# A change to a kernel

A Trainium2 kernel in raw Bass. Each change is traced through the code before it is run; then its result is given, and at the end why.

## The inputs

From the reference program:

~~~python
kernel_name = 'mk_adaln_ffn_d2_seqx_r4_6e4a70'
~~~

The reference program's inputs, by name, type and shape:

~~~text
x: float32 [64, 64, 256]
cond_512: float32 [64, 128]
L0_cond_weight: float32 [256, 256]
L0_cond_bias: float32 [256]
L0_cond_affine_w: float32 [256, 128]
L0_cond_affine_b: float32 [256]
L0_ffn_w1: float32 [1024, 256]
L0_ffn_conv_w: float32 [1024, 1, 3]
L0_ffn_conv_b: float32 [1024]
L0_ffn_w2: float32 [256, 1024]
L1_cond_W_dec: float32 [128, 7710]
L1_cond_b_dec: float32 [7710]
L1_cond_V: float32 [30, 256]
L1_ffn_W_fc: float32 [1024, 256]
L1_ffn_ln_w: float32 [1024]
L1_ffn_ln_b: float32 [1024]
L1_ffn_W_proj: float32 [256, 1024]
~~~

## The kernel

This version passes the check below. Parts that the changes do not touch are left out, as marked.

~~~python
from contextlib import ExitStack
import concourse.bass as bass
from concourse import mybir
F32 = mybir.dt.float32
F32R = mybir.dt.float32r
BF16 = mybir.dt.bfloat16
ALU = mybir.AluOpType
ACT = mybir.ActivationFunctionType
AX_X = mybir.AxisListType.X
P = 128
ROUND = 12582912.0
def adaln_ffn_program(
    nc: bass.Bass,
    x: bass.AP,
    x_t: bass.AP,
    cond_t: bass.AP,
    style_w: bass.AP,
    style_b: bass.AP,
    mod_w: bass.AP,
    mod_bias: bass.AP,
    w1_t: bass.AP,
    conv_w: bass.AP,
# ... lines 23 to 34 left out
):
    TOKENS, C = x.shape
    BATCHES = cond_t.shape[1]
    SEQ = TOKENS // BATCHES
    HID = w1_t.shape[2]
    RANK = dec_b.shape[2]
    CK = C // P
    HC = HID // P
    GT = 512
    GROUPS = TOKENS // GT
    GB = GT // SEQ
    TT = GT // P
    KP = 32
    WN = HID * C
    UNITS = CK * KP // 8
    GAIN = float(P) ** -0.5
    POOL_MUL = 4
    DVE_MUL = HC - POOL_MUL
    FIRST_LOOP = 2
    LAST_LOOP = GROUPS - 2
    with ExitStack() as ctx:
        def sb(name, shape, dt=F32):
            return ctx.enter_context(nc.sbuf_tensor(name, shape, dt))
        def pb(name, shape):
            return ctx.enter_context(nc.psum_tensor(name, shape, F32))
        def sem(name):
            return ctx.enter_context(nc.semaphore(name))
# ... lines 62 to 72 left out
        w2q = sb("w2q", [P, HC, C], BF16)
# ... lines 74 to 112 left out
        square = sb("square", [P, 4, GT])
# ... lines 114 to 153 left out
        demod_ready = sem("demod_ready")
# ... lines 155 to 163 left out
        xq_lo_ready = sem("xq_lo_ready")
# ... lines 165 to 173 left out
        scale_ready = sem("scale_ready")
# ... lines 175 to 180 left out
        x1t_psum = sem("x1t_psum")
        x1t_ready = sem("x1t_ready")
        u_taken = sem("u_taken")
        z_psum = sem("z_psum")
        z_high = sem("z_high")
        z_split = sem("z_split")
        f_psum = sem("f_psum")
        gelu_done = sem("gelu_done")
        square_done = sem("square_done")
        square_added = sem("square_added")
        proj_psum = sem("proj_psum")
        ln_step = sem("ln_step")
        rstd_ready = sem("rstd_ready")
        def wait_past(eng, s, n):
            if not isinstance(n, int) or n > 0:
                eng.wait_ge(s, n)
        def num(g):
            j, s = g
            return s if isinstance(j, int) and j == 0 else 2 * j + s
        def half_of(g):
            j, s = g
            return s // 2 if isinstance(j, int) and j == 0 else j + s // 2
        def schedule(eng, step):
            for i in range(-1, FIRST_LOOP):
                step(0, i)
            with eng.Fori(FIRST_LOOP // 2, LAST_LOOP // 2) as j:
                step(j, 0)
                step(j, 1)
            for i in range(LAST_LOOP, GROUPS + 2):
                step(0, i)
        def stages(j, s):
            def at(d):
                if isinstance(j, int) and not 0 <= s + d < GROUPS:
                    return None
                return (j, s + d)
            return at(2), at(1), at(0), at(-1), at(-2)
        block = ctx.enter_context(nc.Block())
        @block.sync
        def _(sp):
# ... lines 220 to 226 left out
            sp.dma_start(raw["w1"], w1_t.rearrange("p a b -> p (a b)")).then_inc(ld_w["w1"], 16)
            sp.dma_start(raw["w2"], w2_t.rearrange("p a b -> p (a b)")).then_inc(ld_w["w2"], 16)
            sp.dma_start(convw_s[:, :, :], conv_w).then_inc(ld_conv, 16)
            sp.dma_start(convb_s[:, :], conv_b).then_inc(ld_conv, 16)
            sp.dma_start(xt_in[:, 1, :, :], x_t[:, :, GT:2 * GT]).then_inc(ld_xt[1], 16)
            sp.dma_start(raw["fc"], fc_t.rearrange("p a b -> p (a b)")).then_inc(ld_w["fc"], 16)
            sp.dma_start(raw["proj"], proj_t.rearrange("p a b -> p (a b)")).then_inc(ld_w["proj"], 16)
            sp.dma_start(decw_s, dec_w).then_inc(ld_dec, 16)
# ... lines 235 to 256 left out
            with sp.Fori(0, GROUPS // 2 - 2) as j:
                for s in range(2):
                    load_xt((j, s + 4))
                    store((j, s))
            with sp.Fori(GROUPS // 2 - 2, GROUPS // 2) as j:
                for s in range(2):
                    store((j, s))
            sp.wait_ge(stored, 16 * GROUPS)
        @block.gpsimd
        def _(pool):
            nc.gpsimd.memset(ident[:, :], 0.0).then_inc(consts_ready, 1)
            nc.gpsimd.memset(ones[:, :], 1.0).then_inc(consts_ready, 1)
            nc.gpsimd.memset(minus_half[:, :], -0.5).then_inc(consts_ready, 1)
            nc.gpsimd.memset(u_all[:, :, :, RANK:KP], 0.0).then_inc(consts_ready, 1)
            nc.gpsimd.memset(wst[:, :, C:C + 1], 1.0).then_inc(consts_ready, 1)
            nc.gpsimd.memset(wst[:, :, C + 1:C + 2], -1.0).then_inc(consts_ready, 1)
            pool.wait_ge(consts_ready, 6)
            nc.gpsimd.affine_select(out=ident[:, :], in_=ident[:, :], compare_op=ALU.not_equal, fill=1.0,
                                    base=0, pattern=[[-1, P]], channel_multiplier=1).then_inc(consts_ready, 1)
            def modulate(g):
                n = num(g)
                pool.wait_ge(ld_xt[g[1] % 2], 16 * (half_of(g) + 1))
                pool.wait_ge(setup_dve, 2)
                wait_past(pool, y_psum, 2 * n)
                for k in range(CK):
                    nc.gpsimd.tensor_tensor(
                        xm[:, k, :].rearrange("p (b t) -> p b t", b=GB),
                        xt_in[:, g[1] % 2, k, :].rearrange("p (b t) -> p b t", b=GB),
                        style[:, k, bass.ds(n * GB, GB)].unsqueeze(2).broadcast_to([P, GB, SEQ]),
                        ALU.mult).then_inc(xm_ready, 1)
                pool.wait_ge(setup_dve, 5)
                nc.gpsimd.tensor_copy(
                    sel[:, :].rearrange("p (b t) -> p b t", b=GB),
                    ident2[:, bass.ds(n * GB, GB)].bitcast(F32).unsqueeze(2).broadcast_to([P, GB, SEQ])).then_inc(sel_ready, 1)
            def quantise_proj():
                w = raw["proj"]
                pool.wait_ge(wscale_step, 5 + 4 * 3 + 3)
                nc.gpsimd.tensor_scalar(w, w, wstat[:, 3, 2:3], ROUND, ALU.mult, ALU.add).then_inc(proj_quant, 1)
                pool.wait_ge(proj_quant, 1)
                nc.gpsimd.tensor_scalar(w, w, -ROUND, 1.0, ALU.add, ALU.mult).then_inc(proj_quant, 1)
                pool.wait_ge(proj_quant, 2)
                nc.gpsimd.tensor_scalar(w, w, 1.0, -1.0, ALU.min, ALU.max).then_inc(proj_quant, 1)
                pool.wait_ge(proj_quant, 3)
                pool.wait_ge(ld_ln, 48)
                for c in range(HC):
                    nc.gpsimd.tensor_scalar(wst[:, c, 0:C], w[:, c * C:(c + 1) * C], lnw_s[:, c:c + 1], 0.0,
                                            ALU.mult, ALU.add).then_inc(proj_quant, 1)
            def inverse_root(g, t):
                pool.wait_ge(ln_step, 3 * (TT * num(g) + t) + 3)
                nc.gpsimd.tensor_tensor(rstd[:, t:t + 1], ln_stat[:, t, 4:5], minus_half[:, :], ALU.pow)\
                  .then_inc(rstd_ready, 1)
            def add_squares(g, chunks):
                n = num(g)
                total = square_sum[:, g[1] % 2, :]
                for c in chunks:
                    pool.wait_ge(square_done, HC * n + c + 1)
                    if c == 1:
                        nc.gpsimd.tensor_tensor(total, square[:, 0, :], square[:, 1, :], ALU.add)\
                          .then_inc(square_added, 1)
                    else:
                        pool.wait_ge(square_added, (HC - 1) * n + c - 1)
                        nc.gpsimd.tensor_tensor(total, total, square[:, c % 4, :], ALU.add)\
                          .then_inc(square_added, 1)
            def keep_x1(g):
                n = num(g)
                pool.wait_ge(l1_tables, 2)
                for t in range(TT):
                    pool.wait_ge(x1_ready, TT * n + t + 1)
                    nc.gpsimd.tensor_tensor(xs[:, bass.ds(n * TT * C + t * C, C)], x1[:, t, :], lnb_proj[:, :],
                                            ALU.add).then_inc(x1_kept, 1)
            def scale_hidden(g):
                n = num(g)
                pool.wait_ge(scale_ready, n + 1)
                for c in range(DVE_MUL, HC):
                    nc.gpsimd.tensor_tensor(hid[:, c, :], hid[:, c, :], scale_b[:, :], ALU.mult).then_inc(mul_pool, 1)
            def step(j, s):
                a2, a, b, d, e = stages(j, s)
                if a2 is not None:
                    modulate(a2)
                if isinstance(j, int) and s == 0:
                    quantise_proj()
                if d is not None:
                    keep_x1(d)
                if e is not None:
                    inverse_root(e, 0)
                if b is not None:
                    scale_hidden(b)
                if e is not None:
                    inverse_root(e, 1)
                if d is not None:
                    add_squares(d, range(1, 3))
                if e is not None:
                    inverse_root(e, 2)
                if d is not None:
                    add_squares(d, range(3, HC - 2))
                if e is not None:
                    inverse_root(e, 3)
                if d is not None:
                    add_squares(d, range(HC - 2, HC))
            modulate((0, 0))
            schedule(pool, step)
        @block.scalar
        def _(act):
            act.wait_ge(setup_dve, 4)
            nc.scalar.activation(demod_b[:, 0, 0:C], demod_b[:, 1, 0:C], ACT.Sqrt).then_inc(setup_act, 1)
            def weight_sum(n, name):
                act.wait_ge(ld_w[name], 16)
                nc.scalar.activation(hq[:, 0:4, :].rearrange("p a b -> p (a b)"), raw[name], ACT.Abs,
                                     accum_out=wsum[:, n:n + 1]).then_inc(wsum_ready, 1)
                act.wait_ge(wsum_ready, n + 1)
            def centre_tap(n, c):
                act.wait_ge(h_psum, HC * n + c + 1)
                wait_past(act, hq_ready, HC // 2 * n)
                act.wait_ge(ld_conv, 32)
                nc.scalar.activation(hid[:, c, :], hbank[c % 4][:, :], ACT.Identity, bias=convb_s[:, c:c + 1],
                                     scale=convw_s[:, c, 1:2]).then_inc(tap1_done, 1)
            def silu(n, c):
                act.wait_ge(conv_done, HC * n + c + 1)
                nc.scalar.activation(hid[:, c, :], hid[:, c, :], ACT.Silu).then_inc(silu_done, 1)
            def take_demod(g, u):
                n = num(g)
                act.wait_ge(demod_psum, 2 * n + u + 1)
                wait_past(act, y_scaled, 2 * n)
                if isinstance(n, int) and n == 0:
                    act.wait_ge(setup_dve, 12)
                nc.scalar.activation(demod_b[:, u, :], gbank[0][:, :], ACT.Copy).then_inc(demod_ready, 1)
            def gelu_chunk(g, c):
                n, p = num(g), g[1] % 2
                act.wait_ge(f_psum, HC * n + c + 1)
                if c == 0:
                    act.wait_ge(l1_tables, 2)
                nc.scalar.activation(gelu[:, p, c, :], hbank[c % 4][:, :], ACT.Gelu).then_inc(gelu_done, 1)
            def square_chunk(g, c):
                n, p = num(g), g[1] % 2
                act.wait_ge(gelu_done, HC * n + c + 1)
                if c >= 4:
                    act.wait_ge(square_added, (HC - 1) * n + max(c - 4, 1))
                else:
                    wait_past(act, square_added, (HC - 1) * n)
                nc.scalar.activation(square[:, c % 4, :], gelu[:, p, c, :], ACT.Square).then_inc(square_done, 1)
            def gelus(g, chunks):
                for c in chunks:
                    gelu_chunk(g, c)
                    if c > chunks[0]:
                        square_chunk(g, c - 1)
                square_chunk(g, chunks[-1])
            def take_x1t(g):
                n = num(g)
                for k in range(CK):
                    act.wait_ge(x1t_psum, 2 * n + k + 1)
                    wait_past(act, z_psum, n)
                    nc.scalar.activation(x1_t[:, k, :], gbank[k][:, :], ACT.Copy).then_inc(x1t_ready, 1)
            def high_z(g):
                n = num(g)
                act.wait_ge(z_psum, n + 1)
                wait_past(act, f_psum, HC * n)
                nc.scalar.activation(z_parts[:, :], gbank[1][:, :], ACT.Copy).then_inc(z_high, 1)
            def take_u(g):
                n = num(g)
                act.wait_ge(u_copied, UNITS)
                wait_past(act, z_psum, n)
                for k in range(CK):
                    nc.scalar.activation(
# ... lines 420 to 422 left out
            def take_scale(g):
                n = num(g)
                act.wait_ge(scale_psum, n + 1)
                wait_past(act, hq_ready, HC // 2 * n)
                nc.scalar.activation(scale_b[:, :], gbank[0][:, :], ACT.Copy).then_inc(scale_ready, 1)
            def high_xq(g):
                n = num(g)
                for k in range(CK):
                    act.wait_ge(xqt_psum, 2 * n + k + 1)
                    wait_past(act, h_psum, HC * n)
                    nc.scalar.activation(xq_hi[:, k, :], gbank[k][:, :], ACT.Copy).then_inc(xq_hi_ready, 1)
            def step(j, s):
                _, a, b, d, e = stages(j, s)
                setup = s if isinstance(j, int) else None
                if setup == 0:
                    act.wait_ge(wquant_step, 6)
                for c in range(HC):
                    if b is not None:
                        centre_tap(num(b), c)
                        if c >= 2:
                            silu(num(b), c - 2)
                    if c in (1, 3) and a is not None:
                        take_demod(a, c // 2)
                if b is not None:
                    silu(num(b), HC - 2)
                    silu(num(b), HC - 1)
                if setup == -1:
                    weight_sum(2, "fc")
                    weight_sum(3, "proj")
                if d is not None:
                    take_x1t(d)
                    high_z(d)
                if b is not None:
                    take_scale(b)
                if d is not None:
                    gelus(d, range(0, HC // 2))
                if a is not None:
                    high_xq(a)
                if d is not None:
                    gelus(d, range(HC // 2, HC))
                if b is not None:
                    take_u(b)
            weight_sum(0, "w1")
            weight_sum(1, "w2")
            schedule(act, step)
        @block.vector
        def _(dve):
# ... lines 470 to 507 left out
            dve.wait_ge(wscale_step, 5)
            def weight_scale(n):
                done = 5 + 4 * n
                dve.wait_ge(wtotal_ready, n + 1)
                nc.vector.tensor_scalar(wstat[:, n, 0:1], pbank[n % 2][:, 0:1], 1.0 / WN, None, ALU.mult)\
                  .then_inc(wscale_step, 1)
                dve.wait_ge(wscale_step, done + 1)
                if n < 2:
                    nc.vector.tensor_scalar(wstat[:, n, 1:2], wstat[:, n, 0:1], 1e-5, None, ALU.max)\
                      .then_inc(wscale_step, 1)
                else:
                    nc.vector.tensor_scalar(wstat[:, n, 1:2], wstat[:, n, 0:1], 1e-6, None, ALU.add)\
                      .then_inc(wscale_step, 1)
                dve.wait_ge(wscale_step, done + 2)
                nc.vector.reciprocal(wstat[:, n, 2:3], wstat[:, n, 1:2]).then_inc(wscale_step, 1)
                dve.wait_ge(wscale_step, done + 3)
                nc.vector.reciprocal(wstat[:, n, 3:4], wstat[:, n, 2:3]).then_inc(wscale_step, 1)
                dve.wait_ge(wscale_step, done + 4)
            def ternary(n, name, to):
                w = raw[name]
                nc.vector.tensor_scalar(w, w, wstat[:, n, 2:3], ROUND, ALU.mult, ALU.add).then_inc(wquant_step, 1)
                dve.wait_ge(wquant_step, 3 * n + 1)
                nc.vector.tensor_scalar(w, w, -ROUND, 1.0, ALU.add, ALU.min).then_inc(wquant_step, 1)
                dve.wait_ge(wquant_step, 3 * n + 2)
                nc.vector.tensor_scalar(to, w, -1.0, None, ALU.max).then_inc(wquant_step, 1)
            def decoder_unit(unit):
                k, r = divmod(unit, KP // 8)
                r *= 8
                m = min(8, RANK - r)
                dve.wait_ge(ld_dec, 64)
                dve.wait_ge(u_ready, unit + 1)
                nc.vector.tensor_tensor(
                    u_all[:, k, :, r:r + m].rearrange("p b r -> p r b"),
                    pbank[unit % 2][:, 0:m * BATCHES].rearrange("p (r b) -> p r b", r=m),
                    decb_s[:, k, r:r + m].unsqueeze(2).broadcast_to([P, m, BATCHES]),
                    ALU.add).then_inc(u_copied, 1)
            def decoder_last():
                dve.wait_ge(u_ready, UNITS + 1)
                nc.vector.tensor_tensor(u_last, pbank[0][:, 0:P], declb_s, ALU.add).then_inc(u_last_step, 1)
                dve.wait_ge(u_last_step, 1)
                nc.vector.tensor_copy(u_last_parts[:, :], u_last).then_inc(u_last_step, 1)
                dve.wait_ge(u_last_step, 2)
                nc.vector.tensor_tensor(u_last_parts[64:128, :], u_last[64:128, :],
                                        u_last_parts[64:128, :].bitcast(F32), ALU.subtract)\
                  .then_inc(u_last_step, 1)
            def combined_weight():
                for m in range(2):
                    cols = slice(m * GT, (m + 1) * GT)
                    dve.wait_ge(g_ready, m + 1)
                    nc.vector.tensor_copy(g_parts[:, cols], pbank[m][:, :]).then_inc(wquant_step, 1)
                    dve.wait_ge(wquant_step, 9 + 3 * m + 1)
                    for q in (1, 3):
                        rows = slice(q * KP, q * KP + KP)
                        nc.vector.tensor_tensor(g_parts[rows, cols], pbank[m][rows, :],
                                                g_parts[rows, cols].bitcast(F32), ALU.subtract)\
                          .then_inc(wquant_step, 1)
            def norm_tables():
                dve.wait_ge(lnsum_ready, 1)
                nc.vector.tensor_scalar(wst_mean[:, :], pbank[0][:, 0:C], -1.0 / HID, None, ALU.mult)\
                  .then_inc(l1_tables, 1)
                nc.vector.tensor_copy(lnb_proj[:, :], pbank[0][:, C:2 * C]).then_inc(l1_tables, 1)
                dve.wait_ge(l1_tables, 1)
                nc.vector.tensor_tensor(wst[:, :, 0:C], wst[:, :, 0:C],
                                        wst_mean[:, :].unsqueeze(1).broadcast_to([P, HC, C]), ALU.add)\
                  .then_inc(pbank_free, 2)
            def demodulate(g, u):
                n = num(g)
                dve.wait_ge(y_psum, 2 * n + u + 1)
                dve.wait_ge(demod_ready, 2 * n + u + 1)
                wait_past(dve, xqt_psum, 2 * n)
                nc.vector.tensor_tensor(y[:, 2 * u:2 * u + 2, :].rearrange("p t c -> p (t c)"), gbank[1][:, :],
                                        demod_b[:, u, :], ALU.mult).then_inc(y_scaled, 1)
            def clip(g):
                n = num(g)
                dve.wait_ge(y_scaled, 2 * n + 2)
                nc.vector.tensor_scalar(y[:, :, :], y[:, :, :], 256.0, -256.0, ALU.min, ALU.max)\
                  .then_inc(y_clipped, 1)
                dve.wait_ge(y_clipped, n + 1)
                nc.vector.tensor_reduce(y_stat[:, 0, :], y[:, :, :], AX_X, ALU.max,
                                        apply_absolute_value=True).then_inc(y_maxed, 1)
            def quantise(g):
                n = num(g)
                dve.wait_ge(y_maxed, n + 1)
                nc.vector.tensor_scalar(y_stat[:, 1, :], y_stat[:, 0, :], 1e-5, None, ALU.max).then_inc(y_scale, 1)
                dve.wait_ge(y_scale, 5 * n + 1)
                nc.vector.reciprocal(y_stat[:, 2, :], y_stat[:, 1, :]).then_inc(y_scale, 1)
                dve.wait_ge(y_scale, 5 * n + 2)
                nc.vector.tensor_scalar(y_stat[:, 3, :], y_stat[:, 2, :], 127.0, None, ALU.mult).then_inc(y_scale, 1)
                dve.wait_ge(y_scale, 5 * n + 3)
                nc.vector.reciprocal(y_stat[:, 4, :], y_stat[:, 3, :]).then_inc(y_scale, 1)
                for t in range(TT):
                    nc.vector.tensor_scalar(y[:, t, :], y[:, t, :], y_stat[:, 3, t:t + 1], ROUND, ALU.mult,
                                            ALU.add).then_inc(y_rounded, 1)
                    if t == 0:
                        dve.wait_ge(y_scale, 5 * n + 4)
                        nc.vector.tensor_scalar(y_back[:, :], y_stat[:, 4, :], wstat[:, 0, 3:4], None, ALU.mult)\
                          .then_inc(y_scale, 1)
                dve.wait_ge(y_scale, 5 * n + 5)
                for t in range(TT):
                    dve.wait_ge(y_rounded, TT * n + t + 1)
                    nc.vector.tensor_scalar(y[:, t, :], y[:, t, :], -ROUND, y_back[:, t:t + 1], ALU.add,
                                            ALU.mult).then_inc(xq_ready, 1)
            def low_parts(g):
                n = num(g)
                for k in range(CK):
                    dve.wait_ge(xq_hi_ready, 2 * n + k + 1)
                    wait_past(dve, h_psum, HC * n)
                    nc.vector.tensor_tensor(xq_lo[:, k, :], gbank[k][:, :], xq_hi[:, k, :].bitcast(F32),
                                            ALU.subtract).then_inc(xq_lo_ready, 1)
            def tap0(n, c):
                dve.wait_ge(tap1_done, HC * n + c + 1)
# ... lines 619 to 629 left out
            def hidden_max(g):
                n = num(g)
                dve.wait_ge(silu_done, HC * n + HC)
                wait_past(dve, max_t_psum, n)
                nc.vector.tensor_reduce(hid_max[:, :], hid[:, :, :].rearrange("p c t -> p t c"), AX_X, ALU.max,
                                        apply_absolute_value=True).then_inc(hid_maxed, 1)
            def hidden_scale(g):
# ... lines 637 to 639 left out
                nc.vector.tensor_reduce(h_stat[:, 0, :], gbank[0][:, :].rearrange("p (t q) -> p t q", t=TT), AX_X,
                                        ALU.max).then_inc(h_scale, 1)
                dve.wait_ge(h_scale, 6 * n + 1)
                nc.vector.tensor_scalar(h_stat[:, 1, :], h_stat[:, 0, :], 1e-5, None, ALU.max).then_inc(h_scale, 1)
                dve.wait_ge(h_scale, 6 * n + 2)
                nc.vector.reciprocal(h_stat[:, 2, :], h_stat[:, 1, :]).then_inc(h_scale, 1)
# ... lines 646 to 652 left out
            def hidden_quantise(g):
                n = num(g)
                def rounded(c):
# ... lines 656 to 659 left out
                    nc.vector.tensor_scalar(hq[:, c:c + 2, :], hid[:, c:c + 2, :], ROUND, -ROUND, ALU.add, ALU.add)\
                      .then_inc(hq_ready, 1)
                dve.wait_ge(scale_ready, n + 1)
                wait_past(dve, w2_psum, 2 * n)
                for c in range(0, DVE_MUL, 2):
# ... lines 665 to 669 left out
            def residual(g, u):
                n = num(g)
                dve.wait_ge(h_scale, 6 * n + 6)
                dve.wait_ge(ld_x, 16 * GROUPS)
                for t in range(2 * u, 2 * u + 2):
                    dve.wait_ge(w2_psum, 2 * n + u + 1)
                    wait_past(dve, x1t_psum, 2 * n)
                    wait_past(dve, x1_kept, TT * n)
                    nc.vector.scalar_tensor_tensor(
                        out=x1[:, t, :], in0=gbank[t // 2][:, (t % 2) * C:(t % 2 + 1) * C], scalar=h_back[:, t:t + 1],
                        in1=xs[:, bass.ds(n * TT * C + t * C, C)], op0=ALU.mult, op1=ALU.add).then_inc(x1_ready, 1)
            def split_z(g):
                n = num(g)
                dve.wait_ge(z_high, n + 1)
                nc.vector.tensor_tensor(z_parts[64:128, :], gbank[1][64:128, :], z_parts[64:128, :].bitcast(F32),
                                        ALU.subtract).then_inc(z_split, 1)
            def ln_tile(g, t):
                n = num(g)
                at = 3 * (TT * n + t)
                dve.wait_ge(proj_psum, TT * n + t + 1)
                nc.vector.tensor_scalar(ln_stat[:, t, 0:3], pbank[t % 2][:, C:C + 3], 1.0 / HID, None, ALU.mult)\
                  .then_inc(ln_step, 1)
                dve.wait_ge(ln_step, at + 1)
                nc.vector.scalar_tensor_tensor(out=ln_stat[:, t, 3:4], in0=ln_stat[:, t, 0:1],
                                               scalar=ln_stat[:, t, 1:2], in1=ln_stat[:, t, 2:3], op0=ALU.mult,
                                               op1=ALU.add).then_inc(ln_step, 1)
                dve.wait_ge(ln_step, at + 2)
                nc.vector.tensor_scalar(ln_stat[:, t, 4:5], ln_stat[:, t, 3:4], 0.0, 1e-5, ALU.max, ALU.add)\
                  .then_inc(ln_step, 1)
            def finish_tile(g, t):
                n = num(g)
                dve.wait_ge(rstd_ready, TT * n + t + 1)
                dve.wait_ge(x1_kept, TT * n + t + 1)
                xo = xs[:, bass.ds(n * TT * C + t * C, C)]
                nc.vector.scalar_tensor_tensor(out=xo, in0=pbank[t % 2][:, 0:C], scalar=rstd[:, t:t + 1], in1=xo,
                                               op0=ALU.mult, op1=ALU.add)\
                  .then_inc(pbank_free, 1)
            def conv(g, chunks):
                n = num(g)
                for c in chunks:
# ... lines 710 to 714 left out
            def step(j, s):
                _, a, b, d, e = stages(j, s)
                setup = s if isinstance(j, int) else None
                if setup == 0:
                    weight_scale(2)
                    weight_scale(3)
                for c in range(HC):
                    if b is not None:
                        conv(b, [c])
                    if setup == 0:
                        decoder_unit(c)
                    if c in (1, 3) and a is not None:
                        demodulate(a, c // 2)
                    if c in (5, 6) and d is not None:
                        residual(d, c - 5)
                if a is not None:
                    clip(a)
                if setup == 0:
                    decoder_last()
                    ternary(2, "fc", raw["fc"])
                if b is not None:
                    hidden_max(b)
                if e is not None:
                    ln_tile(e, 0)
                    finish_tile(e, 0)
                if b is not None:
                    hidden_scale(b)
                if d is not None:
                    split_z(d)
                if e is not None:
                    ln_tile(e, 1)
                if a is not None:
                    quantise(a)
                if e is not None:
                    finish_tile(e, 1)
                if setup == 0:
                    combined_weight()
                if b is not None:
                    hidden_quantise(b)
                if setup == -1:
                    weight_scale(1)
                    ternary(1, "w2", w2q[:, :, :].rearrange("p a b -> p (a b)"))
                if e is not None:
                    ln_tile(e, 2)
                if a is not None:
                    low_parts(a)
                if setup == 0:
                    norm_tables()
                if e is not None:
                    finish_tile(e, 2)
                    ln_tile(e, 3)
                    finish_tile(e, 3)
            weight_scale(0)
            ternary(0, "w1", w1q[:, :, :].rearrange("p a b -> p (a b)"))
            schedule(dve, step)
        @block.tensor
        def _(pe):
# ... lines 772 to 784 left out
            mm.then_inc(setup_pe, 1)
            def weight_total(n):
                pe.wait_ge(wsum_ready, n + 1)
                pe.wait_ge(consts_ready, 7)
                if n >= 2:
                    pe.wait_ge(wscale_step, 5 + 4 * (n - 2) + 1)
                nc.tensor.matmul(pbank[n % 2][:, 0:1], ones[:, :], wsum[:, n:n + 1], start=True, stop=True)\
                  .then_inc(wtotal_ready, 1)
            def decoder_unit(unit):
                k, r = divmod(unit, KP // 8)
                r *= 8
                pe.wait_ge(ld_dec, 64)
                if unit < 2:
                    pe.wait_ge(wscale_step, 5 + 4 * (2 + unit) + 1)
                else:
                    pe.wait_ge(u_copied, unit - 1)
                for q in range(min(8, RANK - r)):
                    mm = nc.tensor.matmul(pbank[unit % 2][:, q * BATCHES:(q + 1) * BATCHES],
                                          decw_s[:, r + q, k * P:(k + 1) * P], cond_s[:, 0:BATCHES],
                                          start=True, stop=True)
                mm.then_inc(u_ready, 1)
            def decoder_last():
                pe.wait_ge(u_copied, UNITS - 1)
                nc.tensor.matmul(pbank[0][:, 0:P], cond_s[:, :], declw_s, start=True, stop=True)\
                  .then_inc(u_ready, 1)
            def combined_weight():
                pe.wait_ge(ld_ln, 48)
                pe.wait_ge(wquant_step, 9)
                pe.wait_ge(u_copied, UNITS)
                pe.wait_ge(u_last_step, 1)
                w = raw["fc"].rearrange("p (k n) -> p k n", k=CK)
                for m in range(2):
                    for k in range(CK):
                        mm = nc.tensor.matmul(pbank[m][:, :], v_s[:, k, :], w[:, k, m * GT:(m + 1) * GT],
                                              start=(k == 0), stop=(k == CK - 1))
                    mm.then_inc(g_ready, 1)
            def norm_tables():
                pe.wait_ge(wquant_step, 15)
                pe.wait_ge(proj_quant, 3 + HC)
                for c in range(HC):
                    nc.tensor.matmul(pbank[0][:, 0:C], ones[:, :], wst[:, c, 0:C], start=(c == 0), stop=(c == HC - 1))
                for c in range(HC):
                    mm = nc.tensor.matmul(pbank[0][:, C:2 * C], lnb_s[:, c:c + 1].broadcast_to([P, P]),
                                          raw["proj"][:, c * C:(c + 1) * C], start=(c == 0), stop=(c == HC - 1))
                mm.then_inc(lnsum_ready, 1)
            def modulated(g, u):
                n = num(g)
                pe.wait_ge(sel_ready, n + 1)
                if isinstance(n, int) and n == 0:
                    pe.wait_ge(setup_dve, 12)
                if u == 0:
                    wait_past(pe, xq_lo_ready, 2 * n)
                else:
                    pe.wait_ge(demod_ready, 2 * n + 1)
                for h in range(2):
                    t = 2 * u + h
                    pick = sel[:, t * P:(t + 1) * P]
                    mm = nc.tensor.matmul(gbank[0][:, h * C:(h + 1) * C], pick, demod_parts[:, :],
                                          start=True, stop=True)
                mm.then_inc(demod_psum, 1)
                pe.wait_ge(xm_ready, CK * n + CK)
                if u == 1:
                    pe.wait_ge(y_scaled, 2 * n + 1)
                for h in range(2):
                    t = 2 * u + h
                    pick = sel[:, t * P:(t + 1) * P]
                    o = gbank[1][:, h * C:(h + 1) * C]
                    for k in range(CK):
                        nc.tensor.matmul(o, xm[:, k, t * P:(t + 1) * P], modw_s[:, k, :], start=(k == 0),
                                         stop=False)
                    mm = nc.tensor.matmul(o, pick, bias_parts[:, :], start=False, stop=True)
                mm.then_inc(y_psum, 1)
            def transpose_xq(g):
                n = num(g)
                pe.wait_ge(xq_ready, TT * n + TT)
                for k in range(CK):
                    if k == 0:
                        wait_past(pe, demod_ready, 2 * n + 2)
                        wait_past(pe, scale_ready, n)
                    else:
                        pe.wait_ge(y_scaled, 2 * n + 2)
                        wait_past(pe, z_split, n - 1)
                    for t in range(TT):
                        mm = nc.tensor.transpose(gbank[k][:, t * P:(t + 1) * P], y[:, t, k * P:(k + 1) * P],
                                                 ident[:, :])
                    mm.then_inc(xqt_psum, 1)
            def hidden(g, c, after_gelu):
                n = num(g)
                if c == 0:
                    pe.wait_ge(xq_lo_ready, 2 * n + 2)
                    if isinstance(n, int) and n == 0:
                        pe.wait_ge(wquant_step, 3)
# ... lines 877 to 884 left out
                    mm = nc.tensor.matmul(hbank[c % 4][:, :], w1q[:, k, c * P:(c + 1) * P], q[:, k, :],
                                          start=(m == 0), stop=(m == len(parts) - 1))
                mm.then_inc(h_psum, 1)
            def transpose_max(g):
                n = num(g)
                pe.wait_ge(hid_maxed, n + 1)
                wait_past(pe, x1t_ready, 2 * n)
                if isinstance(n, int) and n == 0:
                    pe.wait_ge(demod_ready, 4)
                for t in range(TT):
                    mm = nc.tensor.transpose(gbank[0][:, t * P:(t + 1) * P], hid_max[:, t * P:(t + 1) * P],
                                             ident[:, :])
                mm.then_inc(max_t_psum, 1)
            def spread_scale(g):
                n = num(g)
# ... lines 900 to 904 left out
            def second(g, u):
                n = num(g)
                if u == 0:
                    if isinstance(n, int) and n == 0:
                        pe.wait_ge(wquant_step, 6)
                    pe.wait_ge(hq_ready, HC // 2 * (n + 1))
                if not isinstance(n, int) or n + 2 < GROUPS:
                    pe.wait_ge(y_scaled if u else demod_ready, 2 * (n + 2) + 2)
                elif n + 1 < GROUPS:
                    pe.wait_ge(xq_lo_ready, 2 * (n + 1) + 2)
                else:
                    pe.wait_ge(z_split if u else scale_ready, n if u else n + 1)
                for h in range(2):
                    t = 2 * u + h
                    for c in range(HC):
                        mm = nc.tensor.matmul(gbank[u][:, h * C:(h + 1) * C], hq[:, c, t * P:(t + 1) * P],
                                              w2q[:, c, :], start=(c == 0), stop=(c == HC - 1))
                mm.then_inc(w2_psum, 1)
            def transpose_x1(g):
# ... lines 924 to 930 left out
            def low_rank(g):
                n = num(g)
                pe.wait_ge(x1t_ready, 2 * n + 2)
                pe.wait_ge(u_taken, 2 * n + 2)
                if isinstance(n, int) and n == 0:
# ... lines 936 to 945 left out
                mm.then_inc(z_psum, 1)
            def fc(g, chunks, after_conv):
                n = num(g)
                if isinstance(n, int) and n == 0:
                    pe.wait_ge(wquant_step, 15)
                for c in chunks:
                    if c == 0:
                        pe.wait_ge(z_split, n + 1)
                    if c >= 4:
                        pe.wait_ge(gelu_done, HC * n + c - 3)
                    elif after_conv:
                        pe.wait_ge(conv_done, HC * (n + 1) + c + 5)
                    else:
                        wait_past(pe, gelu_done, HC * (n - 1) + c + 5)
                        wait_past(pe, conv_done, HC * n + c + 5)
                    nc.tensor.matmul(hbank[c % 4][:, :], g_parts[:, c * P:(c + 1) * P], z_parts[:, :], start=True,
                                     stop=True).then_inc(f_psum, 1)
            def project(g, t, chunks):
                n, p = num(g), g[1] % 2
                pj = pbank[t % 2]
                for c in chunks:
                    if c == 0:
                        pe.wait_ge(gelu_done, HC * n + HC)
                        pe.wait_ge(pbank_free, TT * n + t + 1)
                    nc.tensor.matmul(pj[:, 0:C + 2], gelu[:, p, c, t * P:(t + 1) * P], wst[:, c, :],
                                     start=(c == 0), stop=(c == HC - 1))
                if HC - 1 in chunks:
                    pe.wait_ge(square_added, (HC - 1) * n + HC - 1)
                    nc.tensor.matmul(pj[:, C + 2:C + 3], square_sum[:, p, t * P:(t + 1) * P], ones[:, 0:1], start=True,
                                     stop=True).then_inc(proj_psum, 1)
            def step(j, s):
                _, a, b, d, e = stages(j, s)
                setup = s if isinstance(j, int) else None
                place = [0]
                def fill(n):
                    if e is not None:
                        for m in range(place[0], place[0] + n):
                            project(e, m // HC, [m % HC])
                    place[0] += n
                for c in range(HC):
                    if b is not None:
                        hidden(b, c, not isinstance(j, int) or s >= 2)
                    if setup == 0:
                        decoder_unit(c)
                    if c in (1, 3) and a is not None:
                        modulated(a, c // 2)
                    if c in (4, 5) and d is not None:
                        second(d, c - 4)
                fill(5)
                if d is not None:
                    transpose_x1(d)
                fill(4)
                if setup == 0:
                    decoder_last()
                if d is not None:
                    low_rank(d)
                fill(2)
                if b is not None:
                    transpose_max(b)
                fill(4)
                if b is not None:
                    spread_scale(b)
                for c in range(4):
                    if d is not None:
                        fc(d, [c], b is not None)
                    fill(2)
                if setup == 0:
                    combined_weight()
                if a is not None:
                    transpose_xq(a)
                if setup == 0:
                    norm_tables()
                if setup == -1:
                    weight_total(2)
                    weight_total(3)
                for c in range(4, HC):
                    if d is not None:
                        fc(d, [c], b is not None)
                    fill(2)
                fill(TT * HC - place[0])
            weight_total(0)
            weight_total(1)
            schedule(pe, step)
def _layout(i):
    import numpy as np
# ... lines 1031 to 1039 left out
    def quarters(a):
# ... lines 1041 to 1043 left out
        return np.ascontiguousarray(np.tile(padded, (1,) * (a.ndim - 1) + (4,)))
# ... lines 1045 to 1068 left out
def kernel(**inputs):
# ... lines 1070 to 1075 left out
    for name, a in _layout(inputs).items():
        arrays[f"in_{name}"] = a
        args[name] = nc.dram_tensor(f"in_{name}", a.shape, _mybir.dt.from_np(a.dtype), kind="ExternalInput").ap()
    shape = _np.asarray(inputs["x"]).shape
    args["out"] = nc.dram_tensor("out", (shape[0] * shape[1], shape[2]), F32, kind="ExternalOutput").ap()
# ... lines 1081 to 1084 left out
~~~

## The check

Each version is built for the chip and then run in the instruction-level simulator with its race detector on. The run must end, and the outputs must be finite and agree with the reference within bounds. A version can fail by a data race, a semaphore race, a deadlock, NaN or inf, wrong values, a read of memory that it has not written, or a refusal by the build. The simulator fills memory that was never written with NaN and refuses most reads of bytes that still belong to an earlier tile. The race detector takes semaphore waits and drains, with what follows from them, as order. Queue order serves between TensorE's matmuls and transposes, except in the row-tile case below; on another engine it does not order a compute instruction's write after an earlier compute instruction's read, whatever the distance. It also counts as data races, when nothing orders them, two engines on one PSUM bank and 32-partition quadrant, reads included; two matmuls from different row tiles of one tiling mode into one bank and quadrant; and two Pool instructions in which different Q7 cores both read or both write the same 16 partitions, the cores being counted from each operand's start partition. A wait on an engine's compute instruction covers its earlier compute instructions. Most reads of SBUF or PSUM bytes last written under another tensor's name are refused, padding included.

## Change 1, to the kernel above

~~~diff
--- before.py
+++ after.py
@@ -187,7 +187,7 @@
         f_psum = sem("f_psum")
         gelu_done = sem("gelu_done")
         square_done = sem("square_done")
-        square_added = sem("square_added")
+        square_used = sem("square_used")
         proj_psum = sem("proj_psum")
         ln_step = sem("ln_step")
         rstd_ready = sem("rstd_ready")
@@ -267,6 +267,7 @@
             nc.gpsimd.memset(ident[:, :], 0.0).then_inc(consts_ready, 1)
             nc.gpsimd.memset(ones[:, :], 1.0).then_inc(consts_ready, 1)
             nc.gpsimd.memset(minus_half[:, :], -0.5).then_inc(consts_ready, 1)
+            nc.gpsimd.memset(square[:, :, 0:1], 0.0).then_inc(square_used, 4)
             nc.gpsimd.memset(u_all[:, :, :, RANK:KP], 0.0).then_inc(consts_ready, 1)
             nc.gpsimd.memset(wst[:, :, C:C + 1], 1.0).then_inc(consts_ready, 1)
             nc.gpsimd.memset(wst[:, :, C + 1:C + 2], -1.0).then_inc(consts_ready, 1)
@@ -312,11 +313,11 @@
                     pool.wait_ge(square_done, HC * n + c + 1)
                     if c == 1:
                         nc.gpsimd.tensor_tensor(total, square[:, 0, :], square[:, 1, :], ALU.add)\
-                          .then_inc(square_added, 1)
+                          .then_inc(square_used, 2)
                     else:
-                        pool.wait_ge(square_added, (HC - 1) * n + c - 1)
+                        pool.wait_ge(square_used, 4 + HC * n + c)
                         nc.gpsimd.tensor_tensor(total, total, square[:, c % 4, :], ALU.add)\
-                          .then_inc(square_added, 1)
+                          .then_inc(square_used, 1)
             def keep_x1(g):
                 n = num(g)
                 pool.wait_ge(l1_tables, 2)
@@ -331,10 +332,14 @@
                     nc.gpsimd.tensor_tensor(hid[:, c, :], hid[:, c, :], scale_b[:, :], ALU.mult).then_inc(mul_pool, 1)
             def step(j, s):
                 a2, a, b, d, e = stages(j, s)
+                if e is not None:
+                    add_squares(e, range(1, 5))
                 if a2 is not None:
                     modulate(a2)
                 if isinstance(j, int) and s == 0:
                     quantise_proj()
+                if e is not None:
+                    add_squares(e, range(5, HC))
                 if d is not None:
                     keep_x1(d)
                 if e is not None:
@@ -342,17 +347,8 @@
                 if b is not None:
                     scale_hidden(b)
                 if e is not None:
-                    inverse_root(e, 1)
-                if d is not None:
-                    add_squares(d, range(1, 3))
-                if e is not None:
-                    inverse_root(e, 2)
-                if d is not None:
-                    add_squares(d, range(3, HC - 2))
-                if e is not None:
-                    inverse_root(e, 3)
-                if d is not None:
-                    add_squares(d, range(HC - 2, HC))
+                    for t in range(1, TT):
+                        inverse_root(e, t)
             modulate((0, 0))
             schedule(pool, step)
         @block.scalar
@@ -389,17 +385,8 @@
             def square_chunk(g, c):
                 n, p = num(g), g[1] % 2
                 act.wait_ge(gelu_done, HC * n + c + 1)
-                if c >= 4:
-                    act.wait_ge(square_added, (HC - 1) * n + max(c - 4, 1))
-                else:
-                    wait_past(act, square_added, (HC - 1) * n)
+                act.wait_ge(square_used, HC * n + c + 1)
                 nc.scalar.activation(square[:, c % 4, :], gelu[:, p, c, :], ACT.Square).then_inc(square_done, 1)
-            def gelus(g, chunks):
-                for c in chunks:
-                    gelu_chunk(g, c)
-                    if c > chunks[0]:
-                        square_chunk(g, c - 1)
-                square_chunk(g, chunks[-1])
             def take_x1t(g):
                 n = num(g)
                 for k in range(CK):
@@ -439,10 +426,12 @@
                 for c in range(HC):
                     if b is not None:
                         centre_tap(num(b), c)
-                        if c >= 2:
-                            silu(num(b), c - 2)
-                    if c in (1, 3) and a is not None:
-                        take_demod(a, c // 2)
+                    if e is not None:
+                        square_chunk(e, c)
+                    if b is not None and c >= 2:
+                        silu(num(b), c - 2)
+                    if c in (2, 4) and a is not None:
+                        take_demod(a, c // 2 - 1)
                 if b is not None:
                     silu(num(b), HC - 2)
                     silu(num(b), HC - 1)
@@ -452,14 +441,13 @@
                 if d is not None:
                     take_x1t(d)
                     high_z(d)
+                if a is not None:
+                    high_xq(a)
                 if b is not None:
                     take_scale(b)
                 if d is not None:
-                    gelus(d, range(0, HC // 2))
-                if a is not None:
-                    high_xq(a)
-                if d is not None:
-                    gelus(d, range(HC // 2, HC))
+                    for c in range(HC):
+                        gelu_chunk(d, c)
                 if b is not None:
                     take_u(b)
             weight_sum(0, "w1")
@@ -723,45 +711,46 @@
                         conv(b, [c])
                     if setup == 0:
                         decoder_unit(c)
-                    if c in (1, 3) and a is not None:
-                        demodulate(a, c // 2)
+                    if c in (2, 4) and a is not None:
+                        demodulate(a, c // 2 - 1)
+                    if c == 5 and a is not None:
+                        clip(a)
                     if c in (5, 6) and d is not None:
                         residual(d, c - 5)
                 if a is not None:
-                    clip(a)
+                    quantise(a)
+                if setup == -1:
+                    weight_scale(1)
+                    ternary(1, "w2", w2q[:, :, :].rearrange("p a b -> p (a b)"))
                 if setup == 0:
                     decoder_last()
                     ternary(2, "fc", raw["fc"])
+                if e is not None:
+                    ln_tile(e, 0)
                 if b is not None:
                     hidden_max(b)
                 if e is not None:
-                    ln_tile(e, 0)
                     finish_tile(e, 0)
+                if d is not None:
+                    split_z(d)
+                if a is not None:
+                    low_parts(a)
                 if b is not None:
                     hidden_scale(b)
-                if d is not None:
-                    split_z(d)
                 if e is not None:
                     ln_tile(e, 1)
-                if a is not None:
-                    quantise(a)
+                if setup == 0:
+                    combined_weight()
                 if e is not None:
                     finish_tile(e, 1)
-                if setup == 0:
-                    combined_weight()
                 if b is not None:
                     hidden_quantise(b)
-                if setup == -1:
-                    weight_scale(1)
-                    ternary(1, "w2", w2q[:, :, :].rearrange("p a b -> p (a b)"))
                 if e is not None:
                     ln_tile(e, 2)
-                if a is not None:
-                    low_parts(a)
+                    finish_tile(e, 2)
                 if setup == 0:
                     norm_tables()
                 if e is not None:
-                    finish_tile(e, 2)
                     ln_tile(e, 3)
                     finish_tile(e, 3)
             weight_scale(0)
@@ -834,6 +823,7 @@
                     pe.wait_ge(setup_dve, 12)
                 if u == 0:
                     wait_past(pe, xq_lo_ready, 2 * n)
+                    wait_past(pe, scale_ready, n - 1)
                 else:
                     pe.wait_ge(demod_ready, 2 * n + 1)
                 for h in range(2):
@@ -859,8 +849,8 @@
                 pe.wait_ge(xq_ready, TT * n + TT)
                 for k in range(CK):
                     if k == 0:
-                        wait_past(pe, demod_ready, 2 * n + 2)
-                        wait_past(pe, scale_ready, n)
+                        pe.wait_ge(demod_ready, 2 * n + 2)
+                        wait_past(pe, x1t_ready, 2 * (n - 1))
                     else:
                         pe.wait_ge(y_scaled, 2 * n + 2)
                         wait_past(pe, z_split, n - 1)
@@ -888,9 +878,10 @@
             def transpose_max(g):
                 n = num(g)
                 pe.wait_ge(hid_maxed, n + 1)
-                wait_past(pe, x1t_ready, 2 * n)
-                if isinstance(n, int) and n == 0:
-                    pe.wait_ge(demod_ready, 4)
+                if not isinstance(n, int) or n + 1 < GROUPS:
+                    pe.wait_ge(xq_lo_ready, 2 * (n + 1) + 2)
+                else:
+                    pe.wait_ge(x1t_ready, 2 * n)
                 for t in range(TT):
                     mm = nc.tensor.transpose(gbank[0][:, t * P:(t + 1) * P], hid_max[:, t * P:(t + 1) * P],
                                              ident[:, :])
@@ -910,10 +901,12 @@
                     pe.wait_ge(hq_ready, HC // 2 * (n + 1))
                 if not isinstance(n, int) or n + 2 < GROUPS:
                     pe.wait_ge(y_scaled if u else demod_ready, 2 * (n + 2) + 2)
+                elif u == 0:
+                    pe.wait_ge(scale_ready, n + 1)
                 elif n + 1 < GROUPS:
                     pe.wait_ge(xq_lo_ready, 2 * (n + 1) + 2)
                 else:
-                    pe.wait_ge(z_split if u else scale_ready, n if u else n + 1)
+                    pe.wait_ge(z_split, n)
                 for h in range(2):
                     t = 2 * u + h
                     for c in range(HC):
@@ -970,7 +963,7 @@
                     nc.tensor.matmul(pj[:, 0:C + 2], gelu[:, p, c, t * P:(t + 1) * P], wst[:, c, :],
                                      start=(c == 0), stop=(c == HC - 1))
                 if HC - 1 in chunks:
-                    pe.wait_ge(square_added, (HC - 1) * n + HC - 1)
+                    pe.wait_ge(square_used, 4 + HC * n + HC)
                     nc.tensor.matmul(pj[:, C + 2:C + 3], square_sum[:, p, t * P:(t + 1) * P], ones[:, 0:1], start=True,
                                      stop=True).then_inc(proj_psum, 1)
             def step(j, s):
@@ -987,11 +980,11 @@
                         hidden(b, c, not isinstance(j, int) or s >= 2)
                     if setup == 0:
                         decoder_unit(c)
-                    if c in (1, 3) and a is not None:
-                        modulated(a, c // 2)
-                    if c in (4, 5) and d is not None:
-                        second(d, c - 4)
-                fill(5)
+                    if c in (2, 4) and a is not None:
+                        modulated(a, c // 2 - 1)
+                    if c in (5, 6) and d is not None:
+                        second(d, c - 5)
+                fill(4)
                 if d is not None:
                     transpose_x1(d)
                 fill(4)
@@ -999,29 +992,26 @@
                     decoder_last()
                 if d is not None:
                     low_rank(d)
+                fill(3)
+                if a is not None:
+                    transpose_xq(a)
+                if setup == -1:
+                    weight_total(2)
+                    weight_total(3)
                 fill(2)
                 if b is not None:
                     transpose_max(b)
-                fill(4)
+                fill(3)
                 if b is not None:
                     spread_scale(b)
-                for c in range(4):
+                if setup == 0:
+                    combined_weight()
+                for c in range(HC):
                     if d is not None:
                         fc(d, [c], b is not None)
                     fill(2)
                 if setup == 0:
-                    combined_weight()
-                if a is not None:
-                    transpose_xq(a)
-                if setup == 0:
                     norm_tables()
-                if setup == -1:
-                    weight_total(2)
-                    weight_total(3)
-                for c in range(4, HC):
-                    if d is not None:
-                        fc(d, [c], b is not None)
-                    fill(2)
                 fill(TT * HC - place[0])
             weight_total(0)
             weight_total(1)
~~~

### Trace

1. Hunks in order.
- Semaphore `square_added` becomes `square_used`.
- Pool: a memset of `square[:, :, 0:1]`, increment 4.
- `add_squares`: increments 2, 1, 1..., wait `4 + HC * n + c`.
- Pool `step`: squares move from d to e, split around `modulate`; the inverse roots 1..3 are grouped.
- ACT: `square_chunk` waits `square_used`; `gelus` goes; squares run in the c loop for e; `take_demod` at c = 2, 4; `high_xq` goes before `take_scale`.
- DVE: `demodulate` at 2, 4; `clip` at 5; `quantise`, `split_z`, `low_parts` earlier.
- PE `modulated`: extra wait on `scale_ready`. `transpose_xq`: `x1t_ready` replaces `scale_ready`. `transpose_max`: `xq_lo_ready` or `x1t_ready`. `second`: tail waits. `project`: new count.
- PE `step`: `second` at 5, 6; new fills; `transpose_xq` before `transpose_max`; `combined_weight` before the fc chunks.

2. Sizes. UNITS = CK * 4, and `decoder_unit(c)` runs HC times; CK = 2 gives HC = 8. In step i: a = i+1, b = i, d = i-1, e = i-2.

3. Does `square_used` count right? The memset gives 4. Group n adds 2 (c = 1), then 1 for c = 2..7, so 8. Add c waits 4+8n+c: c = 2 needs 4+8n+2, which add 1 gives; c = 7 needs 4+8n+7, given by add 6. `project` waits 4+8n+8, the full sum. Only Pool increments, so no foreign increment can meet a wait.

4. Is a slot of `square` free when ACT writes it? Chunk c waits 8n+c+1. n = 0, c = 0..3: 1..4, met by the memset. c = 4: 13-8 = 5 at n = 0, met by add 1 (6), which read slots 0 and 1. c = 6: 7, reached by add 2, reader of slot 2. n = 1, c = 0: 9 = 4+5, reached by add 4, reader of slot 0. Every reuse is covered. Column 0 is zeroed before the first ACT write by the same wait. The memset is legal for GpSimd in SBUF, and `square` is an `sb` tensor of its own. Whether a setup view such as `decw_s` lies in it is in left-out lines.

5. `square_sum` by parity: add 1 of group n overwrites what project(n-2) read in PE step n. Pool waits `square_done` of n, after gelu(n), after `f_psum` of PE step n+1, later in PE's queue than project(n-2). Pool's own earlier reads of it are covered as well, since square chunk 1 waited 8n+2, beyond group n-2's adds.

6. `gelu` by parity: squares of n-2 now read in step n, gelu(n) writes in step n+1 on the same engine. ACT queue order would not count for a write after a read. The closing chain is `square_done` → Pool adds → `pe.wait_ge(square_used, 4 + HC * n + HC)` in project(n-2) → `f_psum` of n → gelu(n). Covered.

7. gbank[0] along PE step i.
- modulated(a=n, 0): the previous content is the scale of n-2, and `wait_past(pe, scale_ready, n - 1)` covers its read by ACT. The added wait is needed and correct.
- modulated(a,1): `demod_ready` 2n+1.
- second(d,0): `demod_ready` 2(d+2)+2, which is group a. For d = G-2 and G-1 there is no a; the last content is the scale of group d from the step before, and `scale_ready` d+1 covers it.
- transpose_xq(n), k = 0: the last content is x1t of n-2; `x1t_ready` 2(n-1) is its second copy.
- transpose_max(b): the last content is xq of b+1, covered by `xq_lo_ready` 2(b+1)+2, itself behind `xq_hi_ready`. At b = G-1 there is no a, and `x1t_ready` 2b is the x1t of d = b-1.
- spread_scale is partly left out; its place after transpose_max has not changed.

8. gbank[1]: modulated(n,0) waits `xq_lo_ready` 2n; u = 1 waits `y_scaled` 2n+1; second(d,1) waits `y_scaled`. At d = G-2 the last content is xq of G-1, `xq_lo_ready` 2G; at d = G-1 it is z of G-2, `z_split` = G-1 = n. transpose_xq k = 1 waits `z_split` n-1. Two readers at once? ACT high_xq k = 1 runs after `xqt_psum`, itself behind `z_split`; DVE low_parts follows `xq_hi_ready` per k. No shared bank.

9. Cycle in step i between the squares and `modulate`? Pool adds 1..4 need squares 0..4 only. Then `modulate(a2)` needs `y_psum` of a, from PE c = 4, before any project of this step. ACT squares 5..7 need 6, 7, 8 (plus 8n), given by adds 1..3, before `modulate`. Adds 5..7 then let project m = 7 run. No cycle.

10. Cycle later in the step? Fills 4+4 reach m = 7, so `proj_psum` for tile 0 arrives before low_rank. DVE: quantise(a), ln_tile(e,0), hidden_max, finish 0 (Pool inverse_root 0 precedes scale_hidden), split_z, low_parts, hidden_scale. PE: low_rank, m = 8..10, transpose_xq (needs xq_ready and z_split of d, both reachable), m = 11, 12, transpose_max (needs low_parts(a), which needs ACT high_xq, now before take_scale), m = 13..15, spread_scale. Old ACT order would have put high_xq behind take_scale; the hunk moved it, so no cycle. Finish 1 needs Pool past scale_hidden, which needs take_scale after spread_scale, already issued with m = 15 before it. m = 16 needs `pbank_free` 4n+3, finish 0; m = 24 needs finish 1. fc 4..7 need gelus, which follow take_scale. Fill total 4+4+3+2+3+16 = 32 = TT * HC.

11. Setup. Step -1: DVE quantise(0), then weight_scale(1) up to 13, ternary(1) with `wquant_step` 4..6; PE weight_total(3) waits 10 after transpose_xq(0), which needs only quantise(0). ACT does the fc and proj sums first, then high_xq(0). Step 0: DVE decoder_last, ternary(2) to 9, hidden_max, low_parts, hidden_scale, combined_weight to 15; PE in the same order, then norm_tables at 15. e is None, so pbank has no project user; the first is step 2, behind `pbank_free` 2.

12. `clip` at c = 5 waits `y_scaled` 2n+2, given by demodulate at c = 4. The `y` overwrite keeps `xqt_psum` 2n. `z_parts`, `x1_t`, `xq_hi` and `hq` keep their waits. hbank: fc chunks 0..3 still wait conv_done of b's chunks 4..7, 4..7 wait `gelu_done`; the re-wait in `hidden` for the next step is left out, but the order of its gelus is unchanged.

13. The sync loop: load_xt(i+2) comes before store(i-2) and after store(i-3), finished in step i-1, so early adds do not block it on the printed order. Last step i = G+1: only e, eight squares and seven adds, complete.

14. Forecast: no fault in the printed lines. The riskiest new access is gelu(n) overwriting what the delayed squares of n-2 read, closed by project's `square_used` wait ahead of `f_psum`. The remaining risk is in left-out lines, mainly a setup view under `square`. A pass is expected.

Verdict before the run: it passes the check (chance of passing: 85 in 100).

### Result

The version passed the check.

## Why change 1 passed

A near version deadlocked:

~~~text
DeadlockException: Deadlock detected!
simulate(): machine quiescent with 11 timeline(s) still parked — deadlock:
  Core 0: ACT waits for PE, PE waits for ACT.
  The program has branches, so an instruction said to be still to come may never run.
  Core 0: ACT is stuck at I-771 (EventSemaphore, just before kernel.py:378): demod_psum (Sem131) is 2 and must be >= 3. PE I-3052 (Matmult, kernel.py:831) would add 1, but comes 1 instruction after I-3051, where PE is stuck; 9 more instructions would add to it.
[cut]
~~~

From that version to this one:

~~~diff
--- before.py
+++ after.py
@@ -823,5 +823,6 @@
                     pe.wait_ge(setup_dve, 12)
                 if u == 0:
-                    wait_past(pe, scale_ready, n)
+                    wait_past(pe, xq_lo_ready, 2 * n)
+                    wait_past(pe, scale_ready, n - 1)
                 else:
                     pe.wait_ge(demod_ready, 2 * n + 1)
@@ -833,7 +834,5 @@
                 mm.then_inc(demod_psum, 1)
                 pe.wait_ge(xm_ready, CK * n + CK)
-                if u == 0:
-                    wait_past(pe, xq_lo_ready, 2 * n)
-                else:
+                if u == 1:
                     pe.wait_ge(y_scaled, 2 * n + 1)
                 for h in range(2):
~~~

Moving `transpose_xq` ahead of `transpose_max` leaves the spread scale as the last content of `gbank[0]` in a steady step. `modulated` must therefore wait for ACT's copy of it, yet may only wait for a copy already due. In PE step i it handles n = i+1. The last scale belongs to group n-2, from the step before, and `wait_past(pe, scale_ready, n - 1)` names exactly that one.

The near version waited for `scale_ready` n. That count comes from `take_scale` of group n-1 in the same step, which needs the `spread_scale` that PE issues later. The message fits n = 1: `take_demod` needs `demod_psum` 2*1+0+1 = 3 and finds 2, while PE is stuck one instruction before the matmul that would add it. PE's own semaphore is cut from the message; it is likely `scale_ready`.

At n = 1 the corrected scale wait is empty. Step -1 has no b, so `gbank[0]` last held the transposed xq of group 0. `wait_past(pe, xq_lo_ready, 2 * n)`, now ahead of the first matmul, covers its readers, and by PE's order `gbank[1]` too. The rule comes from the code: a wait needs an increment that does not depend on later work of the waiting queue.

On a chip. No chip run of this version is shown, and a pass in the simulator leaves that open.

The trace in hindsight. The forecast was right. Step 7 decided the safety side: it matched `scale_ready` n-1 to group n-2. Two claims there are false at the edge. The first is "the previous content is the scale of n-2". At n = 1 no such group exists; the content is xq of group 0, closed by `xq_lo_ready` 2, which step 8 lists only for `gbank[1]`. The second is that before transpose_xq(n) "the last content is x1t of n-2": at n = 0 and n = 1 there is no d, the content is the demodulation rows of group n, and `pe.wait_ge(demod_ready, 2 * n + 2)` closes it. Step 7 also calls the added wait "needed and correct" without testing that it can be reached, and steps 9 and 10 do not test it either; that is where the near version hung. The other counts hold on recount. Steps 4, 12 and 13 rest partly on left-out lines (views under `square`, the wait in `hidden`, the sync loop); the pass settles these for the simulator.

To carry over. When reordered work changes the last user of a PSUM bank, recompute which group that user belongs to, at the first trips too, and check that the awaited increment does not need an instruction later in the waiting engine's own queue.
